# A change to a kernel

A Trainium2 kernel in raw Bass. Each change is traced through the code before it is run; then its result is given, and at the end why.

## The inputs

The reference program's inputs, by name, type and shape:

~~~text
x: float32 [4, 512, 512]
ctx_1024: float32 [4, 512, 256]
L0_xattn_in_proj_w: float32 [512, 256]
L0_xattn_conv_w: float32 [512, 4]
L0_xattn_conv_b: float32 [512]
L0_xattn_x_proj_w: float32 [48, 512]
L0_xattn_dt_proj_w: float32 [512, 16]
L0_xattn_dt_proj_b: float32 [512]
L0_xattn_A_log: float32 [512, 16]
L0_xattn_D: float32 [512]
L0_ffn_wa: float32 [512, 16]
L0_ffn_rg: float32 [16, 512, 256]
L0_ffn_rgb: float32 [16, 256]
L0_ffn_rw1: float32 [16, 512, 256]
L0_ffn_rb1: float32 [16, 256]
L0_ffn_rw2: float32 [16, 256, 512]
L0_ffn_rb2: float32 [16, 512]
L0_ffn_sg: float32 [2, 512, 256]
L0_ffn_sgb: float32 [2, 256]
L0_ffn_sw1: float32 [2, 512, 256]
L0_ffn_sb1: float32 [2, 256]
L0_ffn_sw2: float32 [2, 256, 512]
L0_ffn_sb2: float32 [2, 512]
~~~

## The kernel

This version passes the check below. Parts that the changes do not touch are left out, as marked.

~~~python
from contextlib import ExitStack
import concourse.bass as bass
from concourse import mybir
F32 = mybir.dt.float32
I32 = mybir.dt.int32
U32 = mybir.dt.uint32
ALU = mybir.AluOpType
ACT = mybir.ActivationFunctionType
AX_X = mybir.AxisListType.X
P = 128
BANK = 512
B, L, D = 4, 512, 512
DM, DI, DS, DR, DC = 256, 512, 16, 16, 4
E, SH, F, TOPK = 16, 2, 256, 2
T = B * L
NT = T // P
LT = L // P
EC = DI // P
KC = D // P
MC = DM // P
FC = F // P
STEPS = B * DS
NBLK = (T * TOPK + E * (P - 1)) // P
SLOTS = 3
RING = 4
XD = DR + 2 * DS
EPS = 1e-5
def kernel_body(nc, x, ctx_t, in_proj_t, conv_w, conv_b, x_proj_t, dt_proj_t, dt_b,
                               a_log, d_skip, wa, r_up, r_b1, r_down, r_b2, s_up, s_bg, s_b1,
                               s_down, s_b2, out):
    xn_dram = nc.dram_tensor("xn_scratch", [T + P, D], F32, kind="Internal").ap()
    pair_dram = nc.dram_tensor("pair_of_slot", [NBLK * P, 2], F32, kind="Internal").ap()
    with ExitStack() as ctx:
        def sb(name, shape, dt=F32):
            return ctx.enter_context(nc.sbuf_tensor(name, shape, dt))
        def sem(name):
            return ctx.enter_context(nc.semaphore(name))
        ps = ctx.enter_context(nc.psum_tensor("ps", [P, 8, BANK], F32))
        r0 = sb("r0", [P, 10240])
        ru = sb("ru", [P, EC * T])
        rd = sb("rd", [P, EC * T])
        rt = sb("rt", [P, NT * DI])
        acc = sb("acc", [P, NT, DI])
        def view(region, start, *shape):
            n = 1
            for s in shape:
                n *= s
            v = region[:, start:start + n]
            if len(shape) == 2:
                v = v.rearrange("p (a b) -> p a b", b=shape[1])
            if len(shape) == 3:
                v = v.rearrange("p (a b c) -> p a b c", b=shape[1], c=shape[2])
            return v
# ... lines 54 to 64 left out
        PROJ_BANK = DT_BANK = (0, 1, 4, 5)
        TURN_BANK = (6, 7, 2, 3)
# ... lines 67 to 69 left out
        MAC = LT - 1
        xb = (view(r0, 8192, LT, D), view(r0, 0, LT, D))
        xn = (view(r0, 6144, LT, D), view(r0, 2048, LT, D))
        gate = view(r0, 4096, EC, L)
        SIDE_BANK = (4, 5, 6, 7)
        xn_t = view(rd, 0, KC, T)
        sup_sb = view(ru, 4096, SH, KC * 2 * F).rearrange("p s (k f) -> p s k f", k=KC)
        sdown_sb = view(ru, 0, SH, FC * D).rearrange("p s (c d) -> p s c d", c=FC)
        sy_t = view(ru, 2048, SH * FC, L)
        hb = view(rd, 0, 2, 2 * F)
        hg = view(rd, 1024, 2, F)
        hy = view(rd, 1536, 2, F)
        hy_t = view(rd, 2048, 2, F)
        y_sb = view(rd, 2560, 2, D)
        yb = view(rd, 3584 + (RING + 2) * D, 2, D)
        b1_all = view(rt, 0, E, 2 * F)
        b2_all = view(ru, 0, E, D)
        xg = view(rd, 3584, RING, D)
        xg_t = view(rd, 3584 + RING * D, 2, D)
        up_w = view(r0, 0, SLOTS, KC * 2 * F).rearrange("p s (k f) -> p s k f", k=KC)
        down_w = view(r0, SLOTS * KC * 2 * F, SLOTS, FC * D).rearrange("p s (c d) -> p s c d", c=FC)
        ident = sb("ident", [P, P])
        before = sb("before", [P, P])
# ... lines 93 to 99 left out
        nega = sb("nega", [P, EC, DS])
        bc = sb("bc", [P, NT, XD])
        bcol = sb("bcol", [P, 2, LT])
        wa_sb = sb("wa_sb", [P, KC, E])
        sbg_sb = sb("sbg_sb", [P, SH, FC])
        sb1_sb = sb("sb1_sb", [P, SH, FC])
        sb2_sb = sb("sb2_sb", [P, SH, D])
# ... lines 107 to 118 left out
        aff = sb("aff", [P, NT, E])
# ... lines 120 to 163 left out
        wsum_made wrec_made weights_ready
        blkc_made blkf_made blkm_made new_made run_made blocks_ready pair_made ids_stored ids_loaded idst_ready ids_ready
        base_stored pad_stored weights_moved
        sh_ready sg_ready sy_ready so_ready so_added
        up_0 up_1 up_2 up_3 down_0 down_1 down_2 down_3 xg_0 xg_1 xg_2 xg_3 xgt_ready xgt_copied h_ready
        hb_ready hg_ready hy_ready hyt_ready hyt_copied o_ready yb_ready y_ready y_even y_odd
        """.split()
        S = {n: sem(n) for n in names}
        def tile(tensor, t):
            return tensor[:, bass.ds(t, 1)].rearrange("p o n -> p (o n)")
        def since(eng, semaphore, count):
            if not (isinstance(count, int) and count <= 0):
                eng.wait_ge(semaphore, count)
        def wait_apart(eng, semaphore, count):
            eng.wait_ge(semaphore, count)
            eng.sem_inc(S["waits_passed"], 1)
# ... lines 180 to 182 left out
        def _(sp):
# ... lines 184 to 191 left out
            sp.dma_start(dtb_sb[:], dt_b).then_inc(s["loaded_scan"], 16)
            sp.dma_start(dskip_sb[:], d_skip).then_inc(s["loaded_scan"], 16)
            sp.dma_start(nega[:], a_log).then_inc(s["loaded_scan"], 16)
            sp.dma_start(wa_sb[:], wa).then_inc(s["loaded_shared"], 16)
            sp.dma_start(sbg_sb[:], s_bg).then_inc(s["loaded_shared"], 16)
            sp.dma_start(sb1_sb[:], s_b1).then_inc(s["loaded_shared"], 16)
            sp.dma_start(sb2_sb[:], s_b2.unsqueeze(0).to_broadcast([P, SH, D])).then_inc(s["loaded_shared"], 16)
            sp.wait_ge(s["u_ready"], NT)
            sp.dma_start(xb[0], x[0]).then_inc(s["x_even"], 16)
            sp.wait_ge(s["dut_ready"], NT)
            sp.dma_start(sup_sb, s_up).then_inc(s["loaded_shared"], 16)
            sp.wait_ge(s["mac_done"], MAC * STEPS)
            sp.dma_start(xb[1], x[1]).then_inc(s["x_odd"], 16)
            sp.dma_start(sdown_sb, s_down).then_inc(s["loaded_sdown"], 16)
            sp.dma_start(b1_all, r_b1.unsqueeze(0).to_broadcast([P, E, 2 * F])).then_inc(s["loaded_bias"], 16)
            for b in range(B):
                if b + 2 < B:
                    sp.wait_ge(s["x1_ready"], (b + 1) * LT)
                    sp.wait_ge(s["gate_ready"], (b + 1) * EC)
                    sp.dma_start(xb[b % 2], x[b + 2]).then_inc(s["x_odd" if b % 2 else "x_even"], 16)
                for lt in range(LT):
                    t = b * LT + lt
                    sp.wait_ge(s["xn_ready"], t + 1)
                    sp.dma_start(xn_dram[t * P:(t + 1) * P, :], xn[b % 2][:, lt, :]).then_inc(s["xn_odd_stored" if b % 2 else "xn_even_stored"], 16)
            sp.wait_ge(s["blocks_ready"], 2)
            sp.wait_ge(s["base_ready"], NT)
# ... lines 218 to 225 left out
            def load_up(j, r):
                if not isinstance(j, int) or j >= SLOTS:
                    wait_apart(sp, s["h_ready"], j - SLOTS + 1)
                load(up_w, r_up, "up", j, r)
            def load_down(j, r):
                if not isinstance(j, int) or j >= SLOTS:
                    wait_apart(sp, s["o_ready"], j - SLOTS + 1)
                load(down_w, r_down, "down", j, r)
# ... lines 234 to 238 left out
            sp.dma_start(pair_r[:].rearrange("j p o -> j (p o)"),
                         pair_dram.rearrange("(j p) o -> j (p o)", p=P)).then_inc(s["ids_loaded"], 16)
            sp.wait_ge(s["sh_ready"], SH * FC * B)
            sp.dma_start(b2_all[:, E // 2:E], r_b2[E // 2:E].unsqueeze(0).to_broadcast([P, E // 2, D])).then_inc(s["loaded_b2"], 16)
            sp.wait_ge(s["so_ready"], NT)
            sp.dma_start(b2_all[:, 0:E // 2], r_b2[0:E // 2].unsqueeze(0).to_broadcast([P, E // 2, D])).then_inc(s["loaded_b2"], 16)
            for j in range(1, RING):
                load_up(j + 2, (j + 2) % RING)
                load_down(j, j)
# ... lines 248 to 256 left out
        def _(pool):
# ... lines 258 to 296 left out
            def rstd_first(b):
                pool.wait_ge(s["ln1_var"], b + 1)
                since(pool, s["gate_ready"], EC * b)
                pool.tensor_tensor(rstd[:], var_eps[:], minus_half[:], ALU.pow).then_inc(s["ln1_rstd"], 1)
# ... lines 301 to 324 left out
            LAG = 3
# ... lines 326 to 338 left out
            for n in range(DS - LAG, DS):
                add_product(B - 1, n, n % 2)
            pool.wait_ge(s["loaded_shared"], 16 * 5)
            pool.tensor_tensor(sb2_sb[:, 0], sb2_sb[:, 0], sb2_sb[:, 1], ALU.add).then_inc(s["b2s_made"], 1)
            pool.wait_ge(s["b2s_made"], 1)
            def rstd_second(b):
                pool.wait_ge(s["ln2_var"], b + 1)
                pool.tensor_tensor(rstd2[:], var_eps2[:], minus_half[:], ALU.pow).then_inc(s["ln2_rstd"], 1)
            def base(b):
                for lt in range(LT):
                    t = b * LT + lt
                    pool.wait_ge(s["xn_ready"], t + 1)
                    pool.tensor_tensor(acc[:, t], acc[:, t], xn[b % 2][:, lt], ALU.add).then_inc(s["base_xn"], 1)
                    pool.wait_ge(s["base_xn"], t + 1)
                    pool.tensor_tensor(acc[:, t], acc[:, t], sb2_sb[:, 0], ALU.add).then_inc(s["base_ready"], 1)
            rstd_second(0)
            for b in range(1, B):
                rstd_first(b)
                base(b - 1)
                rstd_second(b)
            base(B - 1)
            pool.wait_ge(s["slots_ready"], 1)
            pool.wait_ge(s["pair_made"], 1)
            pool.wait_ge(s["weights_ready"], TOPK)
# ... lines 363 to 383 left out
            BEHIND = 4
# ... lines 385 to 400 left out
        def _(act):
# ... lines 402 to 413 left out
            def silu(i):
                b, ec = i // EC, i % EC
                act.wait_ge(s["conv_done"], i + 1)
                act.activation(u[:, b, ec], conv[:, i % 4], ACT.Silu).then_inc(s["u_ready"], 1)
            def copy_x_dbl(b):
                act.wait_ge(s["xd_ready"], b + 1)
                act.copy(x_dbl[0:XD, b], ps[0:XD, 2]).then_inc(s["xd_copied"], 1)
# ... lines 421 to 424 left out
            def copy_d_u(t):
                act.wait_ge(s["dsk_ready"], t + 1)
                act.copy(acc[:, t], ps[:, 6 + t % 2]).then_inc(s["dsk_copied"], 1)
# ... lines 428 to 453 left out
            def logarithm(b):
                act.wait_ge(s["lost_made"], b + 1)
                act.activation(one_e[:, b % 2], one_e[:, b % 2], ACT.Ln).then_inc(s["ln_made"], 1)
# ... lines 457 to 477 left out
            def decays(k, half):
                for ec in range(EC):
                    since(act, s["state_ready"], EC * (k - 2) + ec + 1)
                    act.activation(decay[:, half, ec, 1:L], delta[:, ec, ds((k // DS) * L + 1, L - 1)], ACT.Exp,
                                   scale=nega[:, ec, ds(k % DS, 1)]).then_inc(s["decay_ready"], 1)
            def product(k, half):
                t = (k // DS) * LT + MAC
                since(act, s["prod_added"], k - 1)
                act.wait_ge(s["st_ready"], LT * (k + 1))
                act.activation(prod[:, half], ps[:, 4 + MAC], ACT.Copy,
                               scale=tile(bc, t)[:, ds(k % DS + DR + DS, 1)]).then_inc(s["prod_made"], 1)
# ... lines 489 to 493 left out
                for half in range(2):
                    decays(2 * kk + half, half)
                    product(2 * kk + half - 2, half)
            product(STEPS - 2, 0)
            product(STEPS - 1, 1)
            def gates(b):
                act.wait_ge(s["ln1_ready"], b + 1)
                since(act, s["gt_ready"], LT * b)
                for ec in range(EC):
                    act.activation(gate[:, ec], xb[b % 2][:, ec], ACT.Silu, bias=shift[:, ec:ec + 1],
                                   scale=rstd[:, ec:ec + 1]).then_inc(s["gate_ready"], 1)
            def turn_normed(b):
                for lt in range(LT):
                    t = b * LT + lt
                    act.wait_ge(s["xnt_ready"], t + 1)
                    act.copy(xn_t[:, :, t * P:(t + 1) * P], ps[:, SIDE_BANK[lt]].rearrange(
                        "p (k n) -> p k n", n=P)).then_inc(s["xnt_copied"], 1)
            def gelu(i):
                q = i % (SH * FC)
                act.wait_ge(s["sh_ready"], i + 1)
                since(act, s["sy_ready"], i - 1)
                act.activation(sg[:, i % 2], ps[:, 2 * (i % 2)], ACT.Gelu,
                               bias=sbg_sb[:, q // FC, q % FC:q % FC + 1]).then_inc(s["sg_ready"], 1)
            act.preload_act_table(ACT.Silu)
            act.wait_ge(s["mac_done"], MAC * STEPS)
            act.wait_ge(s["prod_added"], STEPS)
            act.wait_ge(s["loaded_shared"], 16 * 5)
            gates(0)
            turn_normed(0)
            gates(1)
            gelu(0)
            gelu(1)
            gelu(2)
            turn_normed(1)
            gelu(3)
            gates(2)
            gelu(4)
            gelu(5)
            turn_normed(2)
            gates(3)
            gelu(6)
            gelu(7)
            gelu(8)
            turn_normed(3)
            act.wait_ge(s["logits_ready"], NT)
            act.activation(aff[:].rearrange("p t e -> p (t e)"), ps[:, SIDE_BANK[0], 0:NT * E], ACT.Sigmoid).then_inc(s["aff_ready"], 1)
            for i in range(9, 16):
                gelu(i)
            def turn_tokens(j, half):
                act.wait_ge(s["xgt_ready"], j + 1)
                since(act, s["h_ready"], j - 1)
                act.copy(xg_t[:, half], ps[:, 4]).then_inc(s["xgt_copied"], 1)
            def hidden_gate(j, half):
                act.wait_ge(s["hb_ready"], j + 1)
                act.activation(hg[:, half], hb[:, half, 0:F], ACT.Gelu).then_inc(s["hg_ready"], 1)
            def turn_hidden(j, half):
                act.wait_ge(s["hyt_ready"], j + 1)
                act.copy(hy_t[:, half], ps[:, 2 + half, 0:F]).then_inc(s["hyt_copied"], 1)
            def block_result(j, half, pair):
                act.wait_ge(s["yb_ready"], j + 1)
# ... lines 554 to 585 left out
        def _(dve):
# ... lines 587 to 623 left out
            def first_norm(b):
                dve.wait_ge(s["x_odd" if b % 2 else "x_even"], 16 * (b // 2 + 1))
                for ec in range(EC):
                    dve.bn_stats(stats[:, ec], xb[b % 2][:, ec]).then_inc(s["ln1_stat"], 1)
                dve.wait_ge(s["ln1_stat"], EC * (b + 1))
                for ec in range(EC):
                    dve.bn_aggr(meanvar[:, ec], stats[:, ec]).then_inc(s["ln1_aggr"], 1)
                dve.wait_ge(s["ln1_aggr"], EC * (b + 1))
                since(dve, s["gate_ready"], EC * b)
                dve.tensor_scalar(var_eps[:], meanvar[:, :, 1], EPS, None, ALU.add).then_inc(s["ln1_var"], 1)
                dve.wait_ge(s["ln1_rstd"], b + 1)
                dve.scalar_tensor_tensor(out=shift[:], in0=meanvar[:, :, 0], scalar=-1.0, in1=rstd[:],
                                         op0=ALU.mult, op1=ALU.mult).then_inc(s["ln1_ready"], 1)
# ... lines 637 to 692 left out
            def gate_and_add(b, tiles):
                for lt in tiles:
                    t = b * LT + lt
                    dve.wait_ge(s["gt_ready"], t + 1)
                    dve.tensor_tensor(acc[:, t], ps[:, SIDE_BANK[lt]], acc[:, t], ALU.mult).then_inc(s["gated"], 1)
                    dve.wait_ge(s["gated"], t + 1)
                    dve.tensor_tensor(acc[:, t], acc[:, t], xb[b % 2][:, lt], ALU.add).then_inc(s["x1_ready"], 1)
                    dve.wait_ge(s["x1_ready"], t + 1)
                    dve.bn_stats(stats2[:, lt], acc[:, t]).then_inc(s["ln2_stat"], 1)
                    dve.wait_ge(s["ln2_stat"], t + 1)
                    dve.bn_aggr(meanvar2[:, lt], stats2[:, lt]).then_inc(s["ln2_aggr"], 1)
            def normed(b):
                dve.wait_ge(s["ln2_aggr"], LT * (b + 1))
                dve.tensor_scalar(var_eps2[:], meanvar2[:, :, 1], EPS, None, ALU.add).then_inc(s["ln2_var"], 1)
                dve.wait_ge(s["ln2_rstd"], b + 1)
                if b >= 2:
                    dve.wait_ge(s["xn_odd_stored" if b % 2 else "xn_even_stored"], 16 * LT * (b // 2))
                    dve.wait_ge(s["xnt_ready"], LT * (b - 1))
                    dve.wait_ge(s["base_xn"], LT * (b - 1))
                for lt in range(LT):
                    dve.tensor_scalar(xn[b % 2][:, lt], acc[:, b * LT + lt], meanvar2[:, lt, 0:1], rstd2[:, lt:lt + 1],
                                      ALU.subtract, ALU.mult).then_inc(s["xn_ready"], 1)
            def hidden_shared(i):
                q = i % (SH * FC)
                dve.wait_ge(s["sg_ready"], i + 1)
                since(dve, s["so_ready"], LT * (i // (SH * FC)))
                dve.scalar_tensor_tensor(out=sy_t[:, q], in0=ps[:, 2 * (i % 2) + 1],
                                         scalar=sb1_sb[:, q // FC, q % FC:q % FC + 1], in1=sg[:, i % 2],
                                         op0=ALU.add, op1=ALU.mult).then_inc(s["sy_ready"], 1)
            def add_shared(b):
                for lt in range(LT):
                    t = b * LT + lt
                    dve.wait_ge(s["so_ready"], t + 1)
                    dve.wait_ge(s["base_ready"], t + 1)
                    dve.tensor_tensor(acc[:, t], ps[:, 6 + lt % 2], acc[:, t], ALU.add).then_inc(s["so_added"], 1)
            def pick_experts():
                dve.wait_ge(s["consts_made"], 7)
                dve.wait_ge(s["aff_ready"], 1)
                for t in range(NT):
                    dve.max(top[:, t], aff[:, t]).then_inc(s["top_made"], 1)
                dve.wait_ge(s["top_made"], NT)
                for t in range(NT):
                    dve.max_index(topi[:, t], top[:, t], aff[:, t]).then_inc(s["topi_made"], 1)
                dve.wait_ge(s["topi_made"], NT)
                dve.tensor_copy(topf[:], topi[:, :, 0:TOPK]).then_inc(s["topf_made"], 1)
                dve.wait_ge(s["topf_made"], 1)
                every_e = iota_f[:, 0:E].unsqueeze(1).to_broadcast([P, NT, E])
                for k in range(TOPK):
                    dve.tensor_tensor(hot[:, k], every_e, topf[:, :, k:k + 1].to_broadcast([P, NT, E]),
                                      ALU.is_equal).then_inc(s["hot_made"], 1)
                dve.wait_ge(s["hot_made"], TOPK)
                dve.tensor_tensor(member[:], hot[:, 0], hot[:, 1], ALU.add).then_inc(s["member_made"], 1)
            def weigh_pairs():
                dve.tensor_tensor(wsum[:], top[:, :, 0], top[:, :, 1], ALU.add).then_inc(s["wsum_made"], 1)
                dve.wait_ge(s["wsum_made"], 1)
                dve.reciprocal(wsum[:], wsum[:]).then_inc(s["wrec_made"], 1)
                dve.wait_ge(s["wrec_made"], 1)
                dve.tensor_copy(pair[:, :, :, 0], tok_f[:].unsqueeze(1).to_broadcast([P, TOPK, NT])).then_inc(s["pair_made"], 1)
                for k in range(TOPK):
                    dve.tensor_tensor(pair[:, k, :, 1], top[:, :, k], wsum[:], ALU.mult).then_inc(s["weights_ready"], 1)
            def place_pairs():
                dve.wait_ge(s["count_ready"], 1)
                dve.tensor_scalar(cnt_blk[:], ps[:, SIDE_BANK[0], 0:E], 1.0 / P, None, ALU.mult).then_inc(s["cnt_made"], 1)
                dve.wait_ge(s["cnt_made"], 1)
                dve.tensor_tensor(full[:], cnt_blk[:].unsqueeze(2).to_broadcast([P, E, E]),
                                  iota_f[:, 0:E].unsqueeze(1).to_broadcast([P, E, E]), ALU.is_gt).then_inc(s["full_made"], 1)
                dve.wait_ge(s["full_made"], 1)
                dve.tensor_reduce(nblk[:], full[:], AX_X, ALU.add).then_inc(s["nblk_made"], 1)
                dve.wait_ge(s["nblk_made"], 1)
                dve.tensor_tensor_scan(blk_end[:], ones[:, 0:E], nblk[:], 0.0, ALU.mult, ALU.add).then_inc(s["end_made"], 1)
                dve.wait_ge(s["end_made"], 1)
                dve.tensor_tensor(slot_base[:], blk_end[:], nblk[:], ALU.subtract).then_inc(s["base_made"], 1)
                dve.wait_ge(s["base_made"], 1)
                dve.wait_ge(s["rank_ready"], 1)
                dve.scalar_tensor_tensor(out=place[:], in0=slot_base[:].unsqueeze(1).to_broadcast([P, NT, E]),
                                         scalar=float(P), in1=ps[:, SIDE_BANK[1], 0:NT * E].rearrange("p (t e) -> p t e", e=E),
                                         op0=ALU.mult, op1=ALU.add).then_inc(s["place_made"], 1)
                dve.wait_ge(s["place_made"], 1)
                for k in range(TOPK):
                    dve.tensor_tensor(picked[:, k], hot[:, k], place[:], ALU.mult).then_inc(s["picked_made"], 1)
                dve.wait_ge(s["picked_made"], TOPK)
                dve.tensor_reduce(slot_f[:], picked[:], AX_X, ALU.add).then_inc(s["slotf_made"], 1)
                dve.wait_ge(s["slotf_made"], 1)
                dve.tensor_copy(slot[:], slot_f[:]).then_inc(s["slots_ready"], 1)
                dve.tensor_tensor(blk_cmp[:], blk_end[:].unsqueeze(1).to_broadcast([P, NBLK, E]),
                                  iota_f[:, 0:NBLK].unsqueeze(2).to_broadcast([P, NBLK, E]), ALU.is_le).then_inc(s["blkc_made"], 1)
                dve.wait_ge(s["blkc_made"], 1)
                dve.tensor_reduce(blk_f[:], blk_cmp[:], AX_X, ALU.add).then_inc(s["blkf_made"], 1)
                dve.wait_ge(s["blkf_made"], 1)
                dve.tensor_scalar(blk_e[:], blk_f[:], float(E - 1), None, ALU.min).then_inc(s["blkm_made"], 1)
                dve.wait_ge(s["blkm_made"], 1)
                dve.memset(blk_new[:, 0:1], 1.0).then_inc(s["new_made"], 1)
                dve.tensor_tensor(blk_new[:, 1:NBLK], blk_e[:, 1:NBLK], blk_e[:, 0:NBLK - 1], ALU.not_equal).then_inc(s["new_made"], 1)
                dve.wait_ge(s["new_made"], 2)
                dve.tensor_copy(blk_load[:], blk_new[:]).then_inc(s["blocks_ready"], 1)
                dve.tensor_tensor_scan(blk_run[:], ones[:, 0:NBLK], blk_new[:], -1.0, ALU.mult, ALU.add).then_inc(s["run_made"], 1)
                dve.wait_ge(s["run_made"], 1)
                rounds = (E - 1) // SLOTS
                turn = iota_f[:, SLOTS:SLOTS * rounds + 1:SLOTS]
                dve.tensor_tensor(blk_cmp[:, :, 0:rounds], blk_run[:].unsqueeze(2).to_broadcast([P, NBLK, rounds]),
                                  turn.unsqueeze(1).to_broadcast([P, NBLK, rounds]), ALU.is_ge).then_inc(s["run_made"], 1)
                dve.wait_ge(s["run_made"], 2)
                dve.tensor_reduce(blk_f[:], blk_cmp[:, :, 0:rounds], AX_X, ALU.add).then_inc(s["run_made"], 1)
                dve.wait_ge(s["run_made"], 3)
                dve.scalar_tensor_tensor(out=blk_slot[:], in0=blk_f[:], scalar=-float(SLOTS), in1=blk_run[:],
                                         op0=ALU.mult, op1=ALU.add).then_inc(s["blocks_ready"], 1)
            every, early, late = range(LT), range(LT // 2), range(LT // 2, LT)
            dve.wait_ge(s["prod_added"], STEPS)
            gate_and_add(0, every)
            normed(0)
            first_norm(1)
            gate_and_add(1, early)
            hidden_shared(0)
            gate_and_add(1, late)
            hidden_shared(1)
            normed(1)
            first_norm(2)
            hidden_shared(2)
            hidden_shared(3)
            add_shared(0)
            gate_and_add(2, early)
            hidden_shared(4)
            gate_and_add(2, late)
            normed(2)
            hidden_shared(5)
            first_norm(3)
            hidden_shared(6)
            gate_and_add(3, early)
            hidden_shared(7)
            gate_and_add(3, late)
            normed(3)
            add_shared(1)
            hidden_shared(8)
            pick_experts()
            hidden_shared(9)
            place_pairs()
            weigh_pairs()
            hidden_shared(10)
            hidden_shared(11)
            add_shared(2)
            hidden_shared(12)
            hidden_shared(13)
            hidden_shared(14)
            hidden_shared(15)
            dve.wait_ge(s["idst_ready"], 1)
            dve.tensor_copy(ids[:], ps[:, SIDE_BANK[0], 0:NBLK]).then_inc(s["ids_ready"], 1)
            dve.tensor_copy(row_w[:], ps[:, SIDE_BANK[0], NBLK:2 * NBLK]).then_inc(s["ids_ready"], 1)
            add_shared(3)
            dve.wait_ge(s["blocks_ready"], 2)
            dve.wait_ge(s["loaded_bias"], 16)
            def hidden(j, half):
                e = dve.value_load(blk_e[0:1, ds(j, 1)], min_val=0, max_val=E - 1)
                dve.wait_ge(s["h_ready"], j + 1)
                dve.tensor_tensor(hb[:, half], ps[:, half], tile(b1_all, e), ALU.add).then_inc(s["hb_ready"], 1)
                since(dve, s["hyt_ready"], j - 1)
                dve.wait_ge(s["hg_ready"], j + 1)
                dve.wait_ge(s["hb_ready"], j + 1)
                dve.tensor_tensor(hy[:, half], hg[:, half], hb[:, half, F:2 * F], ALU.mult).then_inc(s["hy_ready"], 1)
            def add_bias(j, half):
                e = dve.value_load(blk_e[0:1, ds(j, 1)], min_val=0, max_val=E - 1)
                since(dve, s["y_ready"], j - 1)
                dve.wait_ge(s["o_ready"], j + 1)
                dve.tensor_tensor(yb[:, half], ps[:, 6 + half], tile(b2_all, e), ALU.add).then_inc(s["yb_ready"], 1)
            hidden(0, 0)
            hidden(1, 1)
            dve.wait_ge(s["loaded_b2"], 16 * 2)
            for j in (2, 3):
                hidden(j, j % 2)
                add_bias(j - 2, j % 2)
# ... lines 862 to 869 left out
        def _(pe):
# ... lines 871 to 946 left out
            def states(k, half):
                pe.wait_ge(s["state_ready"], EC * (k + 1))
                for lt in range(LT):
                    if lt < MAC:
                        since(pe, s["mac_done"], MAC * (k - 1) + lt + 1)
                    else:
                        since(pe, s["prod_made"], k)
                    for ec in range(EC):
                        mm = pe.transpose(ps[:, 4 + lt, ec * P:(ec + 1) * P], state[:, half, ec, lt * P:(lt + 1) * P], ident[:])
                    mm.then_inc(s["st_ready"], 1)
# ... lines 957 to 963 left out
            states(STEPS - 1, 1)
            def turn_gates(b):
                pe.wait_ge(s["gate_ready"], EC * (b + 1))
                since(pe, s["xnt_copied"], LT * b)
                if b == 2:
                    pe.wait_ge(s["so_added"], LT)
                for lt in range(LT):
                    for ec in range(EC):
                        mm = pe.transpose(ps[:, SIDE_BANK[lt], ec * P:(ec + 1) * P], gate[:, ec, lt * P:(lt + 1) * P], ident[:])
                    mm.then_inc(s["gt_ready"], 1)
            def turn_normed(b):
                for lt in range(LT):
                    pe.wait_ge(s["xn_ready"], b * LT + lt + 1)
                    for kc in range(KC):
                        mm = pe.transpose(ps[:, SIDE_BANK[lt], kc * P:(kc + 1) * P], xn[b % 2][:, lt, kc * P:(kc + 1) * P], ident[:])
                    mm.then_inc(s["xnt_ready"], 1)
            def logits(b):
                pe.wait_ge(s["xnt_copied"], LT * (b + 1))
                for t in range(b * LT, (b + 1) * LT):
                    for kc in range(KC):
                        mm = pe.matmul(ps[:, SIDE_BANK[0], t * E:(t + 1) * E], xn_t[:, kc, t * P:(t + 1) * P], wa_sb[:, kc, :],
                                       start=(kc == 0), stop=(kc == KC - 1))
                    mm.then_inc(s["logits_ready"], 1)
            def up_shared(i):
                b, q = i // (SH * FC), i % (SH * FC)
                e, fc = q // FC, q % FC
                pe.wait_ge(s["xnt_copied"], LT * (b + 1))
                since(pe, s["sy_ready"], i - 1)
                for part in range(2):
                    col = part * F + fc * P
                    for kc in range(KC):
                        mm = pe.matmul(ps[:, 2 * (i % 2) + part], sup_sb[:, e, kc, col:col + P], xn_t[:, kc, b * L:(b + 1) * L],
                                       start=(kc == 0), stop=(kc == KC - 1))
                mm.then_inc(s["sh_ready"], 1)
            def down_shared(b):
                pe.wait_ge(s["sy_ready"], SH * FC * (b + 1))
                if b == 0:
                    pe.wait_ge(s["loaded_sdown"], 16)
                    pe.wait_ge(s["xnt_copied"], LT * 2)
                if b == 1:
                    pe.wait_ge(s["xnt_copied"], LT * B)
                for lt in range(LT):
                    t = b * LT + lt
                    since(pe, s["so_added"], t - 1)
                    for q in range(SH * FC):
                        mm = pe.matmul(ps[:, 6 + lt % 2], sy_t[:, q, lt * P:(lt + 1) * P], sdown_sb[:, q // FC, q % FC, :],
                                       start=(q == 0), stop=(q == SH * FC - 1))
                    mm.then_inc(s["so_ready"], 1)
            def count_and_rank():
                pe.wait_ge(s["member_made"], 1)
                for t in range(NT):
                    mm = pe.matmul(ps[:, SIDE_BANK[0], 0:E], ones[:], member[:, t], start=(t == 0), stop=(t == NT - 1))
                mm.then_inc(s["count_ready"], 1)
                pe.matmul(ps[:, SIDE_BANK[1], 0:NT * E], before[:], member[:].rearrange("p t e -> p (t e)"), start=True, stop=False)
                for t in range(NT - 1):
                    mm = pe.matmul(ps[:, SIDE_BANK[1], (t + 1) * E:NT * E], ones[:],
                                   member[:, t:t + 1].to_broadcast([P, NT - 1 - t, E]), start=False, stop=(t == NT - 2))
                mm.then_inc(s["rank_ready"], 1)
            pe.wait_ge(s["loaded_shared"], 16 * 5)
            pe.wait_ge(s["mac_done"], MAC * STEPS)
            pe.wait_ge(s["prod_made"], STEPS)
            turn_gates(0)
            turn_normed(0)
# ... lines 1027 to 1029 left out
            up_shared(2)
            turn_normed(1)
            up_shared(3)
            down_shared(0)
            turn_gates(2)
            up_shared(4)
            up_shared(5)
            turn_normed(2)
            up_shared(6)
            turn_gates(3)
            up_shared(7)
            up_shared(8)
            turn_normed(3)
            down_shared(1)
            for b in range(B):
                logits(b)
            up_shared(9)
            count_and_rank()
            up_shared(10)
            up_shared(11)
            down_shared(2)
            for i in range(12, 16):
                up_shared(i)
            pe.wait_ge(s["place_made"], 1)
            pe.wait_ge(s["ids_loaded"], 16)
# ... lines 1055 to 1058 left out
            pe.wait_ge(s["blocks_ready"], 2)
            pe.wait_ge(s["sy_ready"], SH * FC * B)
            pe.wait_ge(s["ids_ready"], 2)
            pe.wait_ge(s["so_added"], NT)
            def turn_tokens(j, r, round_):
                pe.wait_ge(s[f"xg_{r}"], 16 * (round_ + 1))
                since(pe, s["xgt_copied"], j)
                for kc in range(KC):
                    mm = pe.transpose(ps[:, 4, kc * P:(kc + 1) * P], xg[:, r, kc * P:(kc + 1) * P], ident[:])
                mm.then_inc(s["xgt_ready"], 1)
# ... lines 1069 to 1118 left out
def _columns(v, n):
    return v.reshape(n, P).T
def _rows(w, n):
    import numpy as np
    w = w.reshape(*w.shape[:-2], n, P, w.shape[-1])
    return np.swapaxes(w, -3, -2)
def kernel(**inputs):
# ... lines 1126 to 1153 left out
    for name, a in laid.items():
        a = np.ascontiguousarray(a)
        arrays[f"in_{name}"] = a
        args.append(nc.dram_tensor(f"in_{name}", a.shape, mybir.dt.from_np(a.dtype), kind="ExternalInput").ap())
    out = nc.dram_tensor("out", [T + P, D], F32, kind="ExternalOutput").ap()
# ... lines 1159 to 1162 left out
~~~

## The check

Each version is built for the chip and then run in the instruction-level simulator with its race detector on. The run must end, and the outputs must be finite and agree with the reference within bounds. A version can fail by a data race, a semaphore race, a deadlock, NaN or inf, wrong values, a read of memory that it has not written, or a refusal by the build. The simulator fills memory that was never written with NaN and refuses most reads of bytes that still belong to an earlier tile. The race detector takes semaphore waits and drains, with what follows from them, as order. Queue order serves between TensorE's matmuls and transposes, except in the row-tile case below; on another engine it does not order a compute instruction's write after an earlier compute instruction's read, whatever the distance. It also counts as data races, when nothing orders them, two engines on one PSUM bank and 32-partition quadrant, reads included; two matmuls from different row tiles of one tiling mode into one bank and quadrant; and two Pool instructions in which different Q7 cores both read or both write the same 16 partitions, the cores being counted from each operand's start partition. A wait on an engine's compute instruction covers its earlier compute instructions. Most reads of SBUF or PSUM bytes last written under another tensor's name are refused, padding included.

## Change 1, to the kernel above

~~~diff
--- before.py
+++ after.py
@@ -2,6 +2,7 @@
 import concourse.bass as bass
 from concourse import mybir
 F32 = mybir.dt.float32
+F32R = mybir.dt.float32r
 I32 = mybir.dt.int32
 U32 = mybir.dt.uint32
 ALU = mybir.AluOpType
@@ -37,9 +38,10 @@
             return ctx.enter_context(nc.semaphore(name))
         ps = ctx.enter_context(nc.psum_tensor("ps", [P, 8, BANK], F32))
         r0 = sb("r0", [P, 10240])
-        ru = sb("ru", [P, EC * T])
-        rd = sb("rd", [P, EC * T])
-        rt = sb("rt", [P, NT * DI])
+        with ExitStack() as first:
+            ru, rd, rt = (first.enter_context(nc.sbuf_tensor(n, [P, EC * T], F32)) for n in ("ru", "rd", "rt"))
+        split = sb("split", [P, 3 * EC * T])
+        split_u, split_d, split_t = (split[:, i * EC * T:(i + 1) * EC * T] for i in range(3))
         acc = sb("acc", [P, NT, DI])
         def view(region, start, *shape):
             n = 1
@@ -72,18 +74,25 @@
         xn = (view(r0, 6144, LT, D), view(r0, 2048, LT, D))
         gate = view(r0, 4096, EC, L)
         SIDE_BANK = (4, 5, 6, 7)
-        xn_t = view(rd, 0, KC, T)
-        sup_sb = view(ru, 4096, SH, KC * 2 * F).rearrange("p s (k f) -> p s k f", k=KC)
-        sdown_sb = view(ru, 0, SH, FC * D).rearrange("p s (c d) -> p s c d", c=FC)
-        sy_t = view(ru, 2048, SH * FC, L)
+        x_head, x_rest = (tuple(view(split_d, (2 * i + part) * KC * L, KC, L) for i in range(2)) for part in range(2))
+        sup_raw = view(ru, SH * KC * 2 * F, SH, KC * 2 * F).rearrange("p s (k f) -> p s k f", k=KC)
+        sup_head, sup_rest = (view(split_u, part * SH * KC * 2 * F, SH, KC * 2 * F).rearrange("p s (k f) -> p s k f", k=KC)
+                              for part in range(2))
+        sdown_raw = view(rt, SH * FC * D, SH, FC * D).rearrange("p s (c d) -> p s c d", c=FC)
+        sdown_head, sdown_rest = (view(split_t, part * SH * FC * D, SH, FC * D).rearrange("p s (c d) -> p s c d", c=FC)
+                                  for part in range(2))
+        sy_raw = view(rt, 2 * SH * FC * D + SH * FC * L, SH * FC, L)
+        sy_head, sy_rest = (view(split_t, 2 * SH * FC * D + part * SH * FC * L, SH * FC, L) for part in range(2))
+        def one_pass(ap):
+            return ap.bitcast(F32R)
         hb = view(rd, 0, 2, 2 * F)
         hg = view(rd, 1024, 2, F)
         hy = view(rd, 1536, 2, F)
         hy_t = view(rd, 2048, 2, F)
         y_sb = view(rd, 2560, 2, D)
         yb = view(rd, 3584 + (RING + 2) * D, 2, D)
-        b1_all = view(rt, 0, E, 2 * F)
-        b2_all = view(ru, 0, E, D)
+        b1_all = view(ru, 0, E, 2 * F)
+        b2_all = view(rt, 0, E, D)
         xg = view(rd, 3584, RING, D)
         xg_t = view(rd, 3584 + RING * D, 2, D)
         up_w = view(r0, 0, SLOTS, KC * 2 * F).rearrange("p s (k f) -> p s k f", k=KC)
@@ -100,7 +109,9 @@
         nega = sb("nega", [P, EC, DS])
         bc = sb("bc", [P, NT, XD])
         bcol = sb("bcol", [P, 2, LT])
-        wa_sb = sb("wa_sb", [P, KC, E])
+        wa_raw = sb("wa_raw", [P, KC, E])
+        wa_rest = sb("wa_rest", [P, KC, E])
+        wa_head = sb("wa_head", [P, KC, E])
         sbg_sb = sb("sbg_sb", [P, SH, FC])
         sb1_sb = sb("sb1_sb", [P, SH, FC])
         sb2_sb = sb("sb2_sb", [P, SH, D])
@@ -164,7 +175,7 @@
         wsum_made wrec_made weights_ready
         blkc_made blkf_made blkm_made new_made run_made blocks_ready pair_made ids_stored ids_loaded idst_ready ids_ready
         base_stored pad_stored weights_moved
-        sh_ready sg_ready sy_ready so_ready so_added
+        sh_ready sg_ready sy_ready syh_made syr_made suph_made supr_made sdh_made sdr_made wah_made war_made xr_made logits_copied so_ready so_added
         up_0 up_1 up_2 up_3 down_0 down_1 down_2 down_3 xg_0 xg_1 xg_2 xg_3 xgt_ready xgt_copied h_ready
         hb_ready hg_ready hy_ready hyt_ready hyt_copied o_ready yb_ready y_ready y_even y_odd
         """.split()
@@ -192,18 +203,17 @@
             sp.dma_start(dtb_sb[:], dt_b).then_inc(s["loaded_scan"], 16)
             sp.dma_start(dskip_sb[:], d_skip).then_inc(s["loaded_scan"], 16)
             sp.dma_start(nega[:], a_log).then_inc(s["loaded_scan"], 16)
-            sp.dma_start(wa_sb[:], wa).then_inc(s["loaded_shared"], 16)
+            sp.dma_start(wa_raw[:], wa).then_inc(s["loaded_shared"], 16)
             sp.dma_start(sbg_sb[:], s_bg).then_inc(s["loaded_shared"], 16)
             sp.dma_start(sb1_sb[:], s_b1).then_inc(s["loaded_shared"], 16)
             sp.dma_start(sb2_sb[:], s_b2.unsqueeze(0).to_broadcast([P, SH, D])).then_inc(s["loaded_shared"], 16)
             sp.wait_ge(s["u_ready"], NT)
             sp.dma_start(xb[0], x[0]).then_inc(s["x_even"], 16)
             sp.wait_ge(s["dut_ready"], NT)
-            sp.dma_start(sup_sb, s_up).then_inc(s["loaded_shared"], 16)
+            sp.dma_start(sup_raw, s_up).then_inc(s["loaded_shared"], 16)
             sp.wait_ge(s["mac_done"], MAC * STEPS)
             sp.dma_start(xb[1], x[1]).then_inc(s["x_odd"], 16)
-            sp.dma_start(sdown_sb, s_down).then_inc(s["loaded_sdown"], 16)
-            sp.dma_start(b1_all, r_b1.unsqueeze(0).to_broadcast([P, E, 2 * F])).then_inc(s["loaded_bias"], 16)
+            sp.dma_start(sdown_raw, s_down).then_inc(s["loaded_sdown"], 16)
             for b in range(B):
                 if b + 2 < B:
                     sp.wait_ge(s["x1_ready"], (b + 1) * LT)
@@ -239,9 +249,9 @@
             sp.dma_start(pair_r[:].rearrange("j p o -> j (p o)"),
                          pair_dram.rearrange("(j p) o -> j (p o)", p=P)).then_inc(s["ids_loaded"], 16)
             sp.wait_ge(s["sh_ready"], SH * FC * B)
-            sp.dma_start(b2_all[:, E // 2:E], r_b2[E // 2:E].unsqueeze(0).to_broadcast([P, E // 2, D])).then_inc(s["loaded_b2"], 16)
+            sp.dma_start(b1_all, r_b1.unsqueeze(0).to_broadcast([P, E, 2 * F])).then_inc(s["loaded_bias"], 16)
             sp.wait_ge(s["so_ready"], NT)
-            sp.dma_start(b2_all[:, 0:E // 2], r_b2[0:E // 2].unsqueeze(0).to_broadcast([P, E // 2, D])).then_inc(s["loaded_b2"], 16)
+            sp.dma_start(b2_all, r_b2.unsqueeze(0).to_broadcast([P, E, D])).then_inc(s["loaded_b2"], 16)
             for j in range(1, RING):
                 load_up(j + 2, (j + 2) % RING)
                 load_down(j, j)
@@ -351,7 +361,16 @@
                     pool.tensor_tensor(acc[:, t], acc[:, t], xn[b % 2][:, lt], ALU.add).then_inc(s["base_xn"], 1)
                     pool.wait_ge(s["base_xn"], t + 1)
                     pool.tensor_tensor(acc[:, t], acc[:, t], sb2_sb[:, 0], ALU.add).then_inc(s["base_ready"], 1)
+            def rest(to, value, head, made):
+                pool.tensor_tensor(one_pass(to), value, head, ALU.subtract).then_inc(s[made], 1)
+            pool.wait_ge(s["wah_made"], 1)
+            rest(wa_rest[:], wa_raw[:], wa_head[:], "war_made")
+            for e in range(SH):
+                pool.wait_ge(s["suph_made"], e + 1)
+                rest(sup_rest[:, e], sup_raw[:, e], sup_head[:, e], "supr_made")
             rstd_second(0)
+            pool.wait_ge(s["sdh_made"], 1)
+            rest(sdown_rest, sdown_raw, sdown_head, "sdr_made")
             for b in range(1, B):
                 rstd_first(b)
                 base(b - 1)
@@ -494,8 +513,13 @@
                 for half in range(2):
                     decays(2 * kk + half, half)
                     product(2 * kk + half - 2, half)
+            act.wait_ge(s["loaded_shared"], 16 * 5)
+            act.copy(one_pass(wa_head[:]), wa_raw[:]).then_inc(s["wah_made"], 1)
             product(STEPS - 2, 0)
+            act.wait_ge(s["dbu_ready"], EC * STEPS)
+            act.copy(one_pass(sup_head[:, 0]), sup_raw[:, 0]).then_inc(s["suph_made"], 1)
             product(STEPS - 1, 1)
+            act.copy(one_pass(sup_head[:, 1]), sup_raw[:, 1]).then_inc(s["suph_made"], 1)
             def gates(b):
                 act.wait_ge(s["ln1_ready"], b + 1)
                 since(act, s["gt_ready"], LT * b)
@@ -506,7 +530,10 @@
                 for lt in range(LT):
                     t = b * LT + lt
                     act.wait_ge(s["xnt_ready"], t + 1)
-                    act.copy(xn_t[:, :, t * P:(t + 1) * P], ps[:, SIDE_BANK[lt]].rearrange(
+                    if b >= 2:
+                        act.wait_ge(s["sh_ready"], SH * FC * (b - 1))
+                        act.wait_ge(s["logits_ready"], LT * (b - 1))
+                    act.copy(one_pass(x_head[b % 2][:, :, lt * P:(lt + 1) * P]), ps[:, SIDE_BANK[lt]].rearrange(
                         "p (k n) -> p k n", n=P)).then_inc(s["xnt_copied"], 1)
             def gelu(i):
                 q = i % (SH * FC)
@@ -514,6 +541,14 @@
                 since(act, s["sy_ready"], i - 1)
                 act.activation(sg[:, i % 2], ps[:, 2 * (i % 2)], ACT.Gelu,
                                bias=sbg_sb[:, q // FC, q % FC:q % FC + 1]).then_inc(s["sg_ready"], 1)
+            def hidden_heads(i):
+                q = i % (SH * FC)
+                act.wait_ge(s["sy_ready"], i + 1)
+                act.copy(one_pass(sy_head[:, q]), sy_raw[:, q]).then_inc(s["syh_made"], 1)
+            def copy_logits(b):
+                act.wait_ge(s["logits_ready"], LT * (b + 1))
+                act.copy(aff[:, b * LT:(b + 1) * LT].rearrange("p t e -> p (t e)"),
+                         ps[:, SIDE_BANK[0], b * LT * E:(b + 1) * LT * E]).then_inc(s["logits_copied"], 1)
             act.preload_act_table(ACT.Silu)
             act.wait_ge(s["mac_done"], MAC * STEPS)
             act.wait_ge(s["prod_added"], STEPS)
@@ -523,22 +558,43 @@
             gates(1)
             gelu(0)
             gelu(1)
+            hidden_heads(0)
+            act.wait_ge(s["loaded_sdown"], 16)
+            act.copy(one_pass(sdown_head), sdown_raw).then_inc(s["sdh_made"], 1)
             gelu(2)
+            hidden_heads(1)
             turn_normed(1)
             gelu(3)
+            hidden_heads(2)
+            hidden_heads(3)
+            copy_logits(0)
             gates(2)
             gelu(4)
             gelu(5)
+            hidden_heads(4)
             turn_normed(2)
+            hidden_heads(5)
             gates(3)
             gelu(6)
+            copy_logits(1)
+            hidden_heads(6)
             gelu(7)
             gelu(8)
+            hidden_heads(7)
             turn_normed(3)
-            act.wait_ge(s["logits_ready"], NT)
-            act.activation(aff[:].rearrange("p t e -> p (t e)"), ps[:, SIDE_BANK[0], 0:NT * E], ACT.Sigmoid).then_inc(s["aff_ready"], 1)
-            for i in range(9, 16):
+            copy_logits(2)
+            copy_logits(3)
+            act.wait_ge(s["logits_copied"], B)
+            act.activation(aff[:], aff[:], ACT.Sigmoid).then_inc(s["aff_ready"], 1)
+            for i in range(9, 12):
                 gelu(i)
+                hidden_heads(i - 1)
+            gelu(12)
+            hidden_heads(11)
+            for i in range(13, 16):
+                gelu(i)
+                hidden_heads(i - 1)
+            hidden_heads(15)
             def turn_tokens(j, half):
                 act.wait_ge(s["xgt_ready"], j + 1)
                 since(act, s["h_ready"], j - 1)
@@ -712,11 +768,22 @@
                 for lt in range(LT):
                     dve.tensor_scalar(xn[b % 2][:, lt], acc[:, b * LT + lt], meanvar2[:, lt, 0:1], rstd2[:, lt:lt + 1],
                                       ALU.subtract, ALU.mult).then_inc(s["xn_ready"], 1)
+            def token_rests(b):
+                for lt in range(LT):
+                    t = b * LT + lt
+                    dve.wait_ge(s["xnt_copied"], t + 1)
+                    cols = slice(lt * P, (lt + 1) * P)
+                    dve.tensor_tensor(one_pass(x_rest[b % 2][:, :, cols]), ps[:, SIDE_BANK[lt]].rearrange("p (k n) -> p k n", n=P),
+                                      x_head[b % 2][:, :, cols], ALU.subtract).then_inc(s["xr_made"], 1)
+            def hidden_rests(i):
+                q = i % (SH * FC)
+                dve.wait_ge(s["syh_made"], i + 1)
+                dve.tensor_tensor(one_pass(sy_rest[:, q]), sy_raw[:, q], sy_head[:, q], ALU.subtract).then_inc(s["syr_made"], 1)
             def hidden_shared(i):
                 q = i % (SH * FC)
                 dve.wait_ge(s["sg_ready"], i + 1)
                 since(dve, s["so_ready"], LT * (i // (SH * FC)))
-                dve.scalar_tensor_tensor(out=sy_t[:, q], in0=ps[:, 2 * (i % 2) + 1],
+                dve.scalar_tensor_tensor(out=sy_raw[:, q], in0=ps[:, 2 * (i % 2) + 1],
                                          scalar=sb1_sb[:, q // FC, q % FC:q % FC + 1], in1=sg[:, i % 2],
                                          op0=ALU.add, op1=ALU.mult).then_inc(s["sy_ready"], 1)
             def add_shared(b):
@@ -800,40 +867,55 @@
             dve.wait_ge(s["prod_added"], STEPS)
             gate_and_add(0, every)
             normed(0)
+            token_rests(0)
             first_norm(1)
             gate_and_add(1, early)
             hidden_shared(0)
             gate_and_add(1, late)
             hidden_shared(1)
+            hidden_rests(0)
             normed(1)
             first_norm(2)
             hidden_shared(2)
+            hidden_rests(1)
+            token_rests(1)
             hidden_shared(3)
+            hidden_rests(2)
+            hidden_rests(3)
             add_shared(0)
             gate_and_add(2, early)
             hidden_shared(4)
             gate_and_add(2, late)
             normed(2)
             hidden_shared(5)
+            hidden_rests(4)
+            token_rests(2)
+            hidden_rests(5)
             first_norm(3)
             hidden_shared(6)
             gate_and_add(3, early)
+            hidden_rests(6)
             hidden_shared(7)
             gate_and_add(3, late)
             normed(3)
+            hidden_rests(7)
+            token_rests(3)
             add_shared(1)
             hidden_shared(8)
+            hidden_rests(8)
             pick_experts()
             hidden_shared(9)
+            hidden_rests(9)
             place_pairs()
             weigh_pairs()
             hidden_shared(10)
+            hidden_rests(10)
             hidden_shared(11)
+            hidden_rests(11)
             add_shared(2)
-            hidden_shared(12)
-            hidden_shared(13)
-            hidden_shared(14)
-            hidden_shared(15)
+            for i in range(12, 16):
+                hidden_shared(i)
+                hidden_rests(i)
             dve.wait_ge(s["idst_ready"], 1)
             dve.tensor_copy(ids[:], ps[:, SIDE_BANK[0], 0:NBLK]).then_inc(s["ids_ready"], 1)
             dve.tensor_copy(row_w[:], ps[:, SIDE_BANK[0], NBLK:2 * NBLK]).then_inc(s["ids_ready"], 1)
@@ -855,7 +937,7 @@
                 dve.tensor_tensor(yb[:, half], ps[:, 6 + half], tile(b2_all, e), ALU.add).then_inc(s["yb_ready"], 1)
             hidden(0, 0)
             hidden(1, 1)
-            dve.wait_ge(s["loaded_b2"], 16 * 2)
+            dve.wait_ge(s["loaded_b2"], 16)
             for j in (2, 3):
                 hidden(j, j % 2)
                 add_bias(j - 2, j % 2)
@@ -964,7 +1046,8 @@
             states(STEPS - 1, 1)
             def turn_gates(b):
                 pe.wait_ge(s["gate_ready"], EC * (b + 1))
-                since(pe, s["xnt_copied"], LT * b)
+                since(pe, s["xr_made"], LT * b)
+                since(pe, s["logits_copied"], b - 1)
                 if b == 2:
                     pe.wait_ge(s["so_added"], LT)
                 for lt in range(LT):
@@ -977,37 +1060,47 @@
                     for kc in range(KC):
                         mm = pe.transpose(ps[:, SIDE_BANK[lt], kc * P:(kc + 1) * P], xn[b % 2][:, lt, kc * P:(kc + 1) * P], ident[:])
                     mm.then_inc(s["xnt_ready"], 1)
+            def split_product(to, operands):
+                n = len(operands)
+                for i, (l_head, l_rest, r_head, r_rest) in enumerate(operands):
+                    pe.matmul(to, one_pass(l_head), one_pass(r_head), start=(i == 0), stop=False)
+                    pe.matmul(to, one_pass(l_head), one_pass(r_rest), start=False, stop=False)
+                    mm = pe.matmul(to, one_pass(l_rest), one_pass(r_head), start=False, stop=(i == n - 1))
+                return mm
             def logits(b):
-                pe.wait_ge(s["xnt_copied"], LT * (b + 1))
+                pe.wait_ge(s["xr_made"], LT * min(b + 2, B))
                 for t in range(b * LT, (b + 1) * LT):
-                    for kc in range(KC):
-                        mm = pe.matmul(ps[:, SIDE_BANK[0], t * E:(t + 1) * E], xn_t[:, kc, t * P:(t + 1) * P], wa_sb[:, kc, :],
-                                       start=(kc == 0), stop=(kc == KC - 1))
+                    cols = slice(t % LT * P, (t % LT + 1) * P)
+                    mm = split_product(ps[:, SIDE_BANK[0], t * E:(t + 1) * E],
+                                       [(x_head[b % 2][:, kc, cols], x_rest[b % 2][:, kc, cols],
+                                         wa_head[:, kc], wa_rest[:, kc]) for kc in range(KC)])
                     mm.then_inc(s["logits_ready"], 1)
             def up_shared(i):
                 b, q = i // (SH * FC), i % (SH * FC)
                 e, fc = q // FC, q % FC
-                pe.wait_ge(s["xnt_copied"], LT * (b + 1))
+                since(pe, s["supr_made"], e + 1 if b == 0 else 0)
+                pe.wait_ge(s["xr_made"], LT * (b + 1))
                 since(pe, s["sy_ready"], i - 1)
                 for part in range(2):
                     col = part * F + fc * P
-                    for kc in range(KC):
-                        mm = pe.matmul(ps[:, 2 * (i % 2) + part], sup_sb[:, e, kc, col:col + P], xn_t[:, kc, b * L:(b + 1) * L],
-                                       start=(kc == 0), stop=(kc == KC - 1))
+                    mm = split_product(ps[:, 2 * (i % 2) + part],
+                                       [(sup_head[:, e, kc, col:col + P], sup_rest[:, e, kc, col:col + P],
+                                         x_head[b % 2][:, kc], x_rest[b % 2][:, kc]) for kc in range(KC)])
                 mm.then_inc(s["sh_ready"], 1)
             def down_shared(b):
-                pe.wait_ge(s["sy_ready"], SH * FC * (b + 1))
+                pe.wait_ge(s["syr_made"], SH * FC * (b + 1))
                 if b == 0:
-                    pe.wait_ge(s["loaded_sdown"], 16)
-                    pe.wait_ge(s["xnt_copied"], LT * 2)
+                    pe.wait_ge(s["sdr_made"], 1)
+                    pe.wait_ge(s["xr_made"], LT * 2)
                 if b == 1:
-                    pe.wait_ge(s["xnt_copied"], LT * B)
+                    pe.wait_ge(s["xr_made"], LT * B)
                 for lt in range(LT):
                     t = b * LT + lt
                     since(pe, s["so_added"], t - 1)
-                    for q in range(SH * FC):
-                        mm = pe.matmul(ps[:, 6 + lt % 2], sy_t[:, q, lt * P:(lt + 1) * P], sdown_sb[:, q // FC, q % FC, :],
-                                       start=(q == 0), stop=(q == SH * FC - 1))
+                    cols = slice(lt * P, (lt + 1) * P)
+                    mm = split_product(ps[:, 6 + lt % 2],
+                                       [(sy_head[:, q, cols], sy_rest[:, q, cols], sdown_head[:, q // FC, q % FC],
+                                         sdown_rest[:, q // FC, q % FC]) for q in range(SH * FC)])
                     mm.then_inc(s["so_ready"], 1)
             def count_and_rank():
                 pe.wait_ge(s["member_made"], 1)
@@ -1030,25 +1123,29 @@
             up_shared(2)
             turn_normed(1)
             up_shared(3)
+            pe.wait_ge(s["war_made"], 1)
+            logits(0)
             down_shared(0)
             turn_gates(2)
             up_shared(4)
             up_shared(5)
             turn_normed(2)
             up_shared(6)
+            logits(1)
             turn_gates(3)
             up_shared(7)
             up_shared(8)
             turn_normed(3)
             down_shared(1)
-            for b in range(B):
-                logits(b)
+            logits(2)
+            logits(3)
             up_shared(9)
             count_and_rank()
             up_shared(10)
             up_shared(11)
+            up_shared(12)
             down_shared(2)
-            for i in range(12, 16):
+            for i in range(13, 16):
                 up_shared(i)
             pe.wait_ge(s["place_made"], 1)
             pe.wait_ge(s["ids_loaded"], 16)
~~~

### Trace

1. The hunks in order.
 - `F32R` is added.
 - `ru`, `rd`, `rt` are allocated in an inner stack that closes, then `split` (3·4·2048 = 24576 elements) takes its place, with `split_u/d/t` over it.
 - Views: `x_head`/`x_rest` in `split_d`; `sup_*` in `ru`/`split_u`; `sdown_*` and `sy_*` in `rt`/`split_t`; `b1_all` moves to `ru`, `b2_all` to `rt`.
 - `wa_sb` becomes `wa_raw`, `wa_rest`, `wa_head`. Twelve semaphores are added.
 - SP: raw destinations; `b1_all` is loaded after `sh_ready`; `b2_all` is one DMA.
 - Pool: `rest` for wa, sup and sdown, the last one between `rstd_second(0)` and the `b` loop.
 - ACT: head copies, reuse waits in `turn_normed`, `hidden_heads`, `copy_logits`, and a new order.
 - DVE: `token_rests`, `hidden_rests`, and `loaded_b2` 16.
 - PE: `xr_made`/`logits_copied` waits, `split_product`, logits spread over the batches, `up_shared(12)` before `down_shared(2)`.

2. Space. `ru`, `rd`, `rt` were 8192 elements each (EC·T = 4·2048, NT·DI = 16·512). `split` is 24576, the same total. The extra is two [P, 4, 16] tiles of 256 B each per partition, which is small growth.

3. Views and names. `x_head` starts at 0 and 4096, `x_rest` at 2048 and 6144. `sup_raw` is 4096..8192 of `ru`; `sup_head` is 0..4096 and `sup_rest` 4096..8192, so `rest` runs in place. Is a raw byte read after it has been rewritten under `split`? `sup_raw[:, 1]` is disjoint from `sup_rest[:, 0]`, and each raw half is read by the ACT copy (`suph_made`) before Pool's `rest`. `sdown_raw` is 2048..4096 with its head at 0..2048, the same pattern. `sy_raw` is 6144..8192, `sy_head` 4096..6144. `hidden_shared` rewrites it under `rt` before each head copy reads it. The names are consistent.

4. Early writes into `ru` 0..2048 by ACT, behind `act.wait_ge(s["dbu_ready"], EC * STEPS)`. What lives there during the scan is in left-out lines (products, turned_products), so that region's last reader cannot be settled from the print.

5. Reuse of `sy`. `hidden_shared(4)` waits `so_ready` ≥ 4, so `down_shared(0)` has read `sy_rest`. `hidden_heads(4)` waits `sy_ready` ≥ 5, which follows that wait. `hidden_rests(4)` waits `syh_made` ≥ 5. PE waits `syr_made` ≥ 4(b+1). Ordered.

6. Reuse of `x_head`. `turn_normed(2)` on ACT waits `sh_ready` ≥ 4 and `logits_ready` ≥ 4, so the matmuls on `x_head[0]` are done. `x_rest[0]` is written by DVE after `xnt_copied` ≥ 9, behind those waits. For b = 3 they are 8 and 8. This holds.

7. Bank 4 shared by logits and side transposes. `logits(0)` waits `xr_made` ≥ 8, so both readers of `turn_normed(1)` have finished; `copy_logits(0)` reads columns 0..63; `turn_gates(2)` waits `logits_copied` ≥ 1 and `xr_made` ≥ 8. `logits(1)` waits `xr_made` ≥ 12, and `turn_gates(3)` waits `logits_copied` ≥ 2. Each group completes before the next `start`, so clearing the bank's bits loses no sum.

8. Bias loads. `b1_all` goes into `ru` after `sh_ready` ≥ 16, when every reader of sup is done. `b2_all` goes into `rt` after `so_ready` ≥ 16. DVE waits `loaded_bias` 16 and `loaded_b2` 16, matching one DMA each.

9. Pool's new waits: what does each depend on? The first needs `wah_made` 1, which ACT makes before `product(STEPS - 2, 0)`. `suph_made` 1 and 2 come around `product(STEPS - 1, 1)`. Those products wait on `st_ready` and `prod_added`, the scan's own traffic; Pool's visible `add_product` calls stand ahead of the rests. No loop shows here.

10. The next wait on Pool:
 `rstd_second(0)`
 `pool.wait_ge(s["sdh_made"], 1)`
 `rest(sdown_rest, sdown_raw, sdown_head, "sdr_made")`
 `for b in range(1, B): rstd_first(b) ...`
 The only line that increments `sdh_made` is on ACT: `act.copy(one_pass(sdown_head), sdown_raw).then_inc(s["sdh_made"], 1)`. Its place in ACT's order is `gates(0)`, `turn_normed(0)`, `gates(1)`, `gelu(0)`, `gelu(1)`, `hidden_heads(0)`, wait `loaded_sdown` 16, then this copy. Can ACT get past `gates(1)` while Pool stands at `sdh_made`?

11. Following `gates(1)`: it begins with `act.wait_ge(s["ln1_ready"], 2)`. `ln1_ready` is incremented once per `first_norm`, at its end. `first_norm(1)` on DVE does `dve.wait_ge(s["ln1_rstd"], 2)` before that increment. `ln1_rstd` is incremented once per `rstd_first(b)`. The call for b = 0 is not printed but must come earlier; the second increment is `rstd_first(1)`, the first statement of the loop in step 10, after the `sdh_made` wait.

12. The values at that point. `ln1_var` reaches 2 once DVE has run `gate_and_add(0)`, `normed(0)`, `token_rests(0)` and the start of `first_norm(1)`. Those need `gates(0)`, `turn_gates(0)`, `rstd_second(0)`, `turn_normed(0)` on PE and ACT, all of which proceed. Then DVE stands at `ln1_rstd` ≥ 2 with value 1; ACT stands at `ln1_ready` ≥ 2 with value 1; Pool stands at `sdh_made` ≥ 1 with value 0. Pool waits for ACT, ACT for DVE, DVE for Pool.

13. Could anything break the ring? An unseen early `rstd_first(1)` would have to wait `ln1_var` 2, which DVE only reaches after `normed(0)`; `normed(0)` waits `ln2_rstd` 1, and that comes from `rstd_second(0)`, printed just ahead of the stuck wait. So `rstd_first(1)` cannot complete earlier. The Trainium skill says the engines are independent processors with their own instruction streams, synchronised only through semaphores, and gives ScalarE, VectorE and GpSimdE strict FIFO queues, so the sdown copy does not overtake `gates(1)` and `rstd_first(1)` does not overtake the wait. SP's load of `sdown_raw` needs only `mac_done` and cannot help. In the version before the change Pool went from `rstd_second(0)` straight to `rstd_first(1)`, which is why this ring was absent.

14. Remaining places, briefly. The `split_product` operands are SBUF views bitcast from outputs written as float32r, both operands alike, with PSUM fp32 output of 512 or 16 columns, within one bank. Pool's rests touch SBUF only. DVE's `token_rests` has a single PSUM input. The printed lines give no ground for a build refusal.

15. Weighing. The three-engine ring of steps 10 to 13 does not depend on timing: every schedule reaches it early in the second phase. The open question of step 4 is only a possibility. The forecast is that the run stops with Pool, ACT and DVE waiting on one another.

Verdict before the run: it deadlocks (chance of passing: 3 in 100).

### Result

The version deadlocked.

~~~text
DeadlockException: Deadlock detected!
simulate(): machine quiescent with 18 timeline(s) still parked — deadlock:
  core 0 I-1732: parked on SemWait { wait: SyncWait { sync_type: semaphore, id: 217, ant_name: Some("sdh_made"), wait_mode: sem_ge_imm, wait_value: Some(1), wait_reg: None }, receive_overhead_ns: 35 }
  core 0 I-2830: parked on SemWait { wait: SyncWait { sync_type: semaphore, id: 158, ant_name: Some("ln1_ready"), wait_mode: sem_ge_imm, wait_value: Some(2), wait_reg: None }, receive_overhead_ns: 4 }
  core 0 I-3574: parked on SemWait { wait: SyncWait { sync_type: semaphore, id: 157, ant_name: Some("ln1_rstd"), wait_mode: sem_ge_imm, wait_value: Some(2), wait_reg: None }, receive_overhead_ns: 7 }
[cut]
~~~

## Trying a fix

Steps 10 to 13 found it: `sdh_made` 1 parks Pool, `ln1_ready` 2 ACT, `ln1_rstd` 2 DVE; the list is cut. Copying sdown before `gates(1)` needs only SP's load. Separately, `logits(3)` may write bank 4 during `copy_logits(2)`'s read; it needs a `logits_copied` wait.

~~~diff
--- before.py
+++ after.py
@@ -556,10 +556,10 @@
             gates(0)
             turn_normed(0)
+            act.wait_ge(s["loaded_sdown"], 16)
+            act.copy(one_pass(sdown_head), sdown_raw).then_inc(s["sdh_made"], 1)
             gates(1)
             gelu(0)
             gelu(1)
             hidden_heads(0)
-            act.wait_ge(s["loaded_sdown"], 16)
-            act.copy(one_pass(sdown_head), sdown_raw).then_inc(s["sdh_made"], 1)
             gelu(2)
             hidden_heads(1)
@@ -1070,4 +1070,5 @@
             def logits(b):
                 pe.wait_ge(s["xr_made"], LT * min(b + 2, B))
+                since(pe, s["logits_copied"], b)
                 for t in range(b * LT, (b + 1) * LT):
                     cols = slice(t % LT * P, (t % LT + 1) * P)
~~~

SP's sdown load waits only for the scan, so ACT feeds `sdh_made` before it needs Pool, and Pool reaches `rstd_first(1)`. The new PE wait asks for at most 3 copies, and `copy_logits(2)`, with what stands ahead of it on ACT, needs nothing queued behind that wait, so no new ring forms. No space or count changes. The early writes into `ru` of step 4 and left-out readers of the moved regions remain the main risk. Chance of passing: 77 in 100.

The patched version passed the check.

The run confirms that the ring is gone; the patched version was not run on a chip. The patch cures it, giving up the place of `gates(1)` ahead of the sdown copy. "needs only SP's load" and "before it needs Pool" are false: `turn_normed(0)`, ahead of the copy, needs `rstd_second(0)`, which Pool issues before its wait. The `logits_copied` wait repeats earlier waits except for `logits(3)`, and no run tested it alone.

## Why change 1 failed

A wait can end only if its producer needs nothing queued behind that wait. This follows from the code and from the strict queue order of these three engines, on the Trainium skill's page on PSUM. Before the change PE read the loaded sdown weights directly behind `loaded_sdown`, so Pool had no part in them.

A chip would be harmed too: the skill's debugging page lists an unsatisfiable set of semaphore waits as a cause of kernel hangs.

The trace in hindsight. The forecast was right, and steps 10 to 12 decided it.

Step 1 miscounts: the change adds ten semaphore names, from `syh_made` to `logits_copied`, not twelve. Step 13 has one false clause: SP's load of `sdown_raw` "needs only `mac_done`". SP's stream also passes `u_ready` NT and `dut_ready` NT before it. The ring is unaffected, since the load is not one of its edges.

Step 11 infers the unprinted `rstd_first(0)`; DVE reaching a wait for 2 agrees with it. Step 4 rested on left-out lines: the patched version keeps those early `sup_head` writes, and the check raises nothing there. It also keeps the `split_product` operands of step 14, and the build accepts them.

Step 7 stops short of `copy_logits(2)`: it waits only for `logits_ready` 12, so in the failing version nothing printed kept PE from writing `logits(3)` into the same bank while ACT reads. The deadlock ended the run before that point, and the patched version orders the two, so no run has shown that race.

To carry over. When a change inserts a cross-engine wait into an engine's stream, follow its producer back through everything queued ahead of it on the other engines, and check whether any of that needs an instruction queued behind the new wait.
